# A change to a kernel

A Trainium2 kernel in raw Bass. Each change is traced through the code before it is run; then its result is given, and at the end why.

## The inputs

From the reference program:

~~~python
kernel_name = 'mk_adj_resnorm_d2_adj_r2_02f29c'
~~~

The reference program's inputs, by name, type and shape:

~~~text
x: float32 [4096, 256]
adj: float32 [4096, 4096]
L0_gnn_W: float32 [256, 256]
L0_gnn_b: float32 [256]
L1_gnn_ptr: int32 [33]
L1_gnn_Wq: float32 [256, 256]
L1_gnn_bq: float32 [256]
L1_gnn_Wk: float32 [256, 256]
L1_gnn_bk: float32 [256]
L1_gnn_Wv: float32 [256, 256]
L1_gnn_bv: float32 [256]
~~~

## The kernel

This version passes the check below. Parts that the changes do not touch are left out, as marked.

~~~python
import concourse.bass as bass
from concourse import mybir
from contextlib import ExitStack
def gnn_then_graph_attention(nc, x, adj, W0, b0, ptr, Wq, bq, Wk, bk, Wv, bv, out):
    F32, F32R, BF16, I32 = mybir.dt.float32, mybir.dt.float32r, mybir.dt.bfloat16, mybir.dt.int32
    ALU, ACT, AX = mybir.AluOpType, mybir.ActivationFunctionType, mybir.AxisListType
    P = 128
    N, F = x.shape
    NPTR = ptr.shape[0]
    GRAPH = 2048 // (NPTR - 1)
    KT = F // P
    RT = N // P
    ST = 8
    NS = RT // ST
    CW = 512
    NC = N // CW
    JT = CW // P
    SLOTS = 4
    DT = (NPTR - 1) * GRAPH // P
    DN = N - DT * P
    DC = DN // CW
    PAIRS = DT // 2
    assert DT == RT // 2 and 2 * GRAPH == P
    SCALE = float(F) ** -0.5
    EPS = 1e-5
    OUTSIDE = 1e30
    NEG = -1e6
    BLOCKS = (2, 3, 0, 1)
    adj_chunks = adj.rearrange("(s t p) (c w) -> s c p t w", t=ST, p=P, w=CW)
    x_tiles = x.rearrange("(t p) f -> p t f", p=P)
    out_tiles = out.rearrange("(t p) f -> t p f", p=P)
# ... lines 32 to 41 stand in the diff
    with ctx:
        def sem(name):
            return ctx.enter_context(nc.semaphore(name))
# ... lines 45 to 49 left out
        identb = sb("identb", [P, P], BF16)
        zerob = sb("zerob", [P, CW], BF16)
        degp = sb("degp", [P, RT, NS], F32)
        deg = sb("deg", [P, RT], F32)
        rdeg = sb("rdeg", [P, RT], F32)
        least = sb("least", [P, RT, NC], F32)
        zpart = sb("zpart", [P, RT, NC], F32)
        ebias = sb("ebias", [P, SLOTS, ST], F32)
# ... lines 58 to 70 left out
        ps = ctx.enter_context(nc.psum_tensor("ps", [P, 8, 512], F32))
# ... lines 72 to 74 left out
        adjb = sb1("adjb", [P, SLOTS, ST, CW], F32)
        anat = sb1("anat", [P, 2, ST, CW], BF16)
        at = sb1("at", [P, JT, ST * P], F32R)
# ... lines 78 to 129 left out
        again = adjb[:, 0, :, :].rearrange("p t w -> p (t w)").rearrange("p (t f) -> p t f", f=F)
# ... lines 131 to 141 left out
        same = sbg("same", [P, CW], F32)
# ... lines 143 to 168 left out
        lnt = sbl("lnt", [P, 6, RT], F32)
        lnb.close()
# ... lines 171 to 177 stand in the diff
        xt_done = sem("xt_done")
        xt_hi_ready = sem("xt_hi_ready")
        xt_lo_ready = sem("xt_lo_ready")
        hid_done = sem("hid_done")
        hsum_ready = sem("hsum_ready")
        hid_hi_ready = sem("hid_hi_ready")
        hid_lo_ready = sem("hid_lo_ready")
        slot_loaded = [sem(f"slot_loaded{q}") for q in range(SLOTS)]
        a_ready = sem("a_ready")
        a_used = sem("a_used")
        t_done = sem("t_done")
        at_ready = [sem(f"at_ready{j}") for j in range(JT)]
        mm_done = sem("mm_done")
        acc_free = sem("acc_free")
# ... lines 192 to 194 left out
        deg_ready = sem("deg_ready")
# ... lines 196 to 237 left out
        outside_cleared = sem("outside_cleared")
        masked = sem("masked")
        least_ready = sem("least_ready")
        ebias_ready = sem("ebias_ready")
        outside_done = sem("outside_done")
        again_loaded = sem("again_loaded")
# ... lines 244 to 246 left out
        d_res = sem("d_res")
        d_bn = sem("d_bn")
        pool_step = sem("pool_step")
# ... lines 250 to 256 stand in the diff
        vd_ps = sem("vd_ps")
        vd_hi_ready = sem("vd_hi_ready")
# ... lines 259 to 314 left out
        DG = DT // 4
# ... lines 316 to 319 left out
        def small_stat(name, u=None):
            at_ = 32 + 2 * ("mx", "t", "m", "bias", "dm", "out", "zs", "z", "rz").index(name)
            return tiny[:, at_:at_ + 2] if u is None else tiny[:, at_ + u:at_ + u + 1]
        rstd_d, shift_d = tiny[:, 50:66], tiny[:, 66:82]
        rstd_s, shift_s = tiny[:, 82:84], tiny[:, 84:86]
# ... lines 325 to 336 stand in the diff
                sp.dma_start(bq_in, bq.rearrange("(k p) -> p k", p=P)).then_inc(weights_loaded, 16)
                sp.dma_start(bk_in, bk.rearrange("(k p) -> p k", p=P)).then_inc(weights_loaded, 16)
                sp.dma_start(ptr_in, ptr[:, None]).then_inc(weights_loaded, 16)
            sp.dma_start(bvs[:], bv[None, :].to_broadcast((P, F))).then_inc(weights_loaded, 16)
            for s in range(NS):
                for n in range(NC):
                    k = NC * s + n
                    if k >= SLOTS:
                        before = divmod(k - SLOTS, NC)
                        sp.wait_ge(a_ready, k - SLOTS + 1)
                        if has_outside(*before):
                            sp.wait_ge(outside_done, outside_count(*before))
# ... lines 349 to 355 stand in the diff
                outside_all = outside_count(NS - 1, NC - 1)
                sp.wait_ge(outside_done, outside_all - 3)
                sp.dma_start(again, x_tiles[:, DT:RT, :]).then_inc(again_loaded, 16)
                sp.wait_ge(outside_done, outside_all - 2)
                sp.dma_start(xs_again[:], x_tiles[:, 0:DT, :]).then_inc(small_again_loaded, 16)
                sp.wait_ge(outside_done, outside_all)
                def load_dense(i, e):
                    sp.dma_start(adjd[:, e, :], adj_rows[i + DT, :, DT * P:N]).then_inc(adjd_loaded[e], 16)
# ... lines 364 to 389 left out
            with sp.Else():
                sp.wait_ge(mm_done, JT * NC * NS)
                sp.dma_start(xre[:], x_tiles).then_inc(xre_loaded, 16)
# ... lines 393 to 409 left out
        def _(pool):
            nc.gpsimd.memset(ident[:], 0.0).then_inc(ident_zeroed, 1)
            nc.gpsimd.memset(zerob[:], 0.0).then_inc(ident_zeroed, 1)
            nc.gpsimd.memset(ones_in, 1.0).then_inc(ones_ready, 1)
            nc.gpsimd.iota(ptr_want, pattern=[[0, 1]], base=0, channel_multiplier=GRAPH).then_inc(ones_ready, 1)
            pool.wait_ge(ident_zeroed, 2)
            nc.gpsimd.affine_select(out=ident[:], in_=ident[:], compare_op=ALU.not_equal, fill=1.0, base=0,
                                    pattern=[[-1, P]], channel_multiplier=1).then_inc(ident_ready, 1)
            nc.gpsimd.memset(least[:], OUTSIDE).then_inc(outside_cleared, 1)
            nc.gpsimd.memset(zpart[:], 0.0).then_inc(outside_cleared, 1)
            for q, value in enumerate((float(F // 4) ** 0.5, F * EPS, float(F) ** 0.5, -0.5)):
                last = nc.gpsimd.memset(consts[:, q, :], value)
# ... lines 422 to 435 stand in the diff
                pool.wait_ge(consts_ready, 1)
                half_d, f_eps, root_f, minus_half = (consts[:, q, :] for q in range(4))
                def reciprocal_std(group, par, n, stats, rstd, shift, ready):
                    d, v, mean = (q[:, 0:n] for q in scratch[par])
# ... lines 440 to 446 left out
                    tt(v, stats[:, :, 2], stats[:, :, 5], ALU.add)
                    link(tt(mean, stats[:, :, 1], stats[:, :, 4], ALU.add))
                    tt(d, d, half_d[:, 0:n], ALU.mult)
                    tt(v, v, f_eps[:, 0:n], ALU.add)
                    link(tt(mean, mean, minus_half[:, 0:n], ALU.mult))
                    link(tt(d, d, d, ALU.mult))
                    link(tt(v, v, d, ALU.add))
                    link(tt(rstd, v, minus_half[:, 0:n], ALU.pow))
                    link(tt(rstd, rstd, root_f[:, 0:n], ALU.mult))
                    tt(shift, mean, rstd, ALU.mult).then_inc(ready, 1)
                def mask_small(m):
                    pool.wait_ge(sadj_loaded, 32 * m + 32)
# ... lines 459 to 464 stand in the diff
                                   shift_d[:, 4 * g:4 * g + 4], d_rstd)
                pool.wait_ge(outside_done, outside_count(NS - 1, NC - 1))
                nc.gpsimd.memset(cross[:], 0.0).then_inc(cross_ready, 1)
                pool.wait_ge(cross_ready, 1)
                nc.gpsimd.memset(cross[0:GRAPH, :, GRAPH:P], -OUTSIDE)
                nc.gpsimd.memset(cross[GRAPH:P, :, 0:GRAPH], -OUTSIDE).then_inc(cross_ready, 1)
# ... lines 471 to 476 left out
                def results_std(m, group, par):
                    pool.wait_ge(bn_ready, 4 * m + 4)
                    reciprocal_std(group, par, 4, bn[:, 18:22, :], rstd_r, shift_r, rstd_ready)
# ... lines 480 to 487 left out
                with pool.Fori(1, PAIRS - 1) as m:
                    body(m)
# ... lines 490 to 495 stand in the diff
        @block.tensor
        def _(pe):
# ... lines 498 to 500 left out
            def product(out_, passes, stationary, moving):
                for i, (a, b, k) in enumerate(passes):
                    last = nc.tensor.matmul(out_, stationary(a, k), moving(b, k), start=(i == 0), stop=(i == len(passes) - 1))
# ... lines 504 to 511 stand in the diff
                    for q in range(4):
# ... lines 513 to 515 left out
            def hidden(g):
# ... lines 517 to 521 left out
                for q in range(4):
                    bank, col = hid_bank(g, q)
                    product(ps[:, bank, col:col + F], hi_lo_passes(((xT_hi, xT_lo), (w0_hi, w0_lo))),
                            lambda xt, k: xt[:, g % 2, k, q * P:(q + 1) * P],
                            lambda w, k: w[:, k, :]).then_inc(hid_done, 1)
            def weights():
# ... lines 528 to 531 left out
                for m in range(KT):
                    cols = slice(m * P, (m + 1) * P)
# ... lines 534 to 538 left out
                for m in range(KT):
                    cols = slice(m * P, (m + 1) * P)
# ... lines 541 to 556 left out
            def transposes(k, par, j):
                pe.wait_ge(a_ready, k + 1)
                for t in range(ST):
# ... lines 560 to 607 stand in the diff
                        for q in range(4):
                            last = nc.tensor.transpose(ps[:, 4 + 2 * (g % 2) + k, q * P:(q + 1) * P],
                                                       y[:, DT + 4 * g + q, k * P:(k + 1) * P], ident[:])
# ... lines 611 to 625 left out
                def dense_scores(m, e, first):
                    pe.wait_ge(t_lo, m + 1)
                    for c in range(DC):
# ... lines 629 to 635 left out
                        if first and not e:
                            pe.wait_ge(vd_free, DT - 3 + c)
# ... lines 638 to 691 left out
                def small_pv(m):
                    pe.wait_ge(spt_lo, m + 1)
                    for u in range(2):
                        cols = slice(u * P, (u + 1) * P)
# ... lines 696 to 821 left out
        def _(act):
# ... lines 823 to 825 left out
            nc.scalar.copy(identb[:], ident[:]).then_inc(identb_ready, 1)
            def xt_hi(g):
                for k in range(KT):
                    act.wait_ge(xt_done, 2 * g + k + 1)
                    if g >= 2:
                        act.wait_ge(hid_done, 4 * (g - 1))
# ... lines 832 to 844 left out
            def evacuate(s, n, j):
                k = NC * s + n
                act.wait_ge(t_done, JT * k + j + 1)
# ... lines 848 to 854 stand in the diff
                if tiles[0] == 0:
                    act.wait_ge(ebias_ready, outside_count(s, n))
                for t in tiles:
                    row = ST * BLOCKS[s] + t
                    w = adjb[:, n % SLOTS, t, :]
                    last = nc.scalar.activation(w, w, ACT.Exp, scale=2 * NEG,
# ... lines 861 to 870 stand in the diff
            act.wait_ge(outside_cleared, 2)
            for s in range(NS):
                for n in range(NC):
                    evacuate(s, n, 0)
                    outside(s, n, range(0, 3))
                    evacuate(s, n, 1)
                    if s >= 1 and n == 0:
                        evacuate(s, n, 2)
                        take_sums(s - 1)
                    outside(s, n, range(3, 6))
                    if not (s >= 1 and n == 0):
                        evacuate(s, n, 2)
                    outside(s, n, range(6, ST))
            act.wait_ge(branch_ready, 1)
            flag = act.value_load(irregular[0:1, 0:1], min_val=0, max_val=1)
            with act.If(flag == 0):
                def normalise_dense(g):
                    act.wait_ge(d_rstd, g + 1)
                    for q in range(4):
                        t = 4 * g + q
                        nc.scalar.activation(y[:, DT + t, :], y[:, DT + t, :], ACT.Identity, scale=rstd_d[:, t:t + 1],
                                             bias=shift_d[:, t:t + 1]).then_inc(d_x, 1)
# ... lines 893 to 910 left out
                def exp_dense(i, e, c):
                    if c == 0:
                        act.wait_ge(max_step, 3 * i + 3)
                    cols = scd[:, e, c * CW:(c + 1) * CW]
                    nc.scalar.activation(cols, cols, ACT.Exp, bias=dense_stat(e, "bias"),
                                         accum_out=dense_stat(e, "z4")[:, c:c + 1]).then_inc(probs, 1)
                def exp_outside(i, e):
                    nc.scalar.activation(dense_stat(e, "out"), dense_stat(e, "m"), ACT.Exp, scale=-1.0,
                                         bias=mout[:, bass.ds(i + DT, 1)]).then_inc(out_exp, 1)
# ... lines 920 to 941 left out
                def small_exp(m):
                    act.wait_ge(smax_step, 4 * m + 4)
                    for u in range(2):
                        nc.scalar.activation(sp_[:, u, :], sp_[:, u, :], ACT.Exp, scale=2.0, bias=small_stat("bias", u),
                                             accum_out=small_stat("zs", u)).then_inc(sprobs, 1)
# ... lines 947 to 953 left out
                def body(m, first=False, last=False):
# ... lines 955 to 976 left out
                    for c in range(DC):
                        exp_dense(2 * m + 1, 1, c)
                    exp_outside(2 * m + 1, 1)
                    pt_split(2 * m, 2)
# ... lines 981 to 990 stand in the diff
                value_dense(0)
                split_dense(2)
# ... lines 993 to 999 left out
                with act.Fori(1, PAIRS - 1) as m:
                    body(m)
                body(PAIRS - 1, last=True)
                for c in range(DC):
# ... lines 1004 to 1010 stand in the diff
                for m in range(KT):
                    act.wait_ge(xn_ready, RT)
# ... lines 1013 to 1021 left out
                with act.Fori(0, RT) as i:
# ... lines 1023 to 1027 left out
                    nc.scalar.activation(sc[:], sc[:], ACT.Exp, bias=stat[:, 0:1], accum_out=stat[:, 1:2]).then_inc(g_exp, 1)
                    for c in range(NC):
                        act.wait_ge(g_pt_ps, NC * i + c + 1)
                        nc.scalar.copy(pT[:, JT * c:JT * (c + 1), :], ps[:, c, :].rearrange("p (t w) -> p t w", w=P)).then_inc(g_pt, 1)
# ... lines 1032 to 1034 left out
        def _(dve):
            dve.wait_ge(w0_split, 1)
            nc.vector.tensor_tensor(w0_lo[:], w0f, w0_hi[:].bitcast(F32), ALU.subtract).then_inc(w0_split, 1)
            def xt_lo(g):
                for k in range(KT):
                    dve.wait_ge(xt_hi_ready, 2 * g + k + 1)
                    if g >= 2:
                        dve.wait_ge(hid_done, 4 * (g - 1))
                    nc.vector.tensor_tensor(xT_lo[:, g % 2, k, :], ps[:, 2 * (g % 2) + k, :],
                                            xT_hi[:, g % 2, k, :].bitcast(F32), ALU.subtract).then_inc(xt_lo_ready, 1)
            def weights_products_and_ptr():
                dve.wait_ge(weights_loaded, 16 * 7)
                dve.wait_ge(ones_ready, 2)
                nc.vector.tensor_tensor(bb_in, bq_in, bk_in, ALU.mult).then_inc(weights_products, 1)
# ... lines 1049 to 1053 left out
                nc.vector.tensor_tensor(ptr_d, ptr_f, ptr_f, ALU.mult).then_inc(ptr_far, 1)
            xt_lo(0)
            for g in range(RT // 4):
# ... lines 1057 to 1060 left out
                for h in range(2):
                    bank, _ = hid_bank(g, 2 * h)
                    dve.wait_ge(hid_done, 4 * g + 2 * h + 2)
                    if g >= 1:
                        dve.wait_ge(hid_lo_ready, 2 * g + h - 1)
                    nc.vector.tensor_tensor(hsum[:, 2 * h:2 * h + 2, :], ps[:, bank, :].rearrange("p (t f) -> p t f", f=F),
                                            b0b[:, None, :].to_broadcast((P, 2, F)), ALU.add).then_inc(hsum_ready, 1)
                for h in range(2):
                    t = 4 * g + 2 * h
# ... lines 1070 to 1075 stand in the diff
                                               g_hi[:, m, :].bitcast(F32), ALU.mult, ALU.subtract)
                nc.vector.tensor_tensor(wv_lo[:, m, 0:F], ps[:, 1, m * F:(m + 1) * F], wv_hi[:, m, 0:F].bitcast(F32), ALU.subtract)
            nc.vector.memset(wv_hi[:, :, F + 1].bitcast(F32), 0.0)
            nc.vector.memset(wv_lo[:, :, F + 1].bitcast(F32), 0.0)
            nc.vector.tensor_scalar(gv[:], wcols[:, 0:KT], 0.5, None, ALU.mult)
            nc.vector.tensor_scalar(bqbk[:], wcols[:, 4:5], 1.0, None, ALU.mult)
            nc.vector.tensor_scalar(irregular[:], ps[0:1, 2, 5:6], 1.0, None, ALU.min).then_inc(branch_ready, 1)
# ... lines 1083 to 1133 stand in the diff
                stt, tt, ts = nc.vector.scalar_tensor_tensor, nc.vector.tensor_tensor, nc.vector.tensor_scalar
                def dense_residual(g):
# ... lines 1136 to 1144 stand in the diff
                    for q in range(4):
                        t = 4 * g + q
                        ts(y[:, DT + t, :], y[:, DT + t, :], rstd_d[:, t:t + 1], shift_d[:, t:t + 1],
                           ALU.mult, ALU.add).then_inc(d_x_first, 1)
                def split_dense(g):
                    for k in range(KT):
                        dve.wait_ge(xd_hi_ready, 2 * g + k + 1)
                        cols = slice(g * CW, (g + 1) * CW)
                        tt(xd_lo[:, k, cols], ps[:, 4 + 2 * (g % 2) + k, :], xd_hi[:, k, cols].bitcast(F32),
                           ALU.subtract).then_inc(xd_lo_ready, 1)
                def value_dense(g):
                    for q in range(4):
# ... lines 1157 to 1159 left out
                        tt(cd[:, t:t + 1], ps[:, q, F:F + 1], bqbk[:], ALU.add).then_inc(vd_free, 1)
# ... lines 1161 to 1166 left out
                def make_scores(i, e, m, between=None):
                    dve.wait_ge(adjd_loaded[e], 16 * m + 16)
                    for c in range(DC):
                        cols = slice(c * CW, (c + 1) * CW)
                        dve.wait_ge(s_ps, 4 * i + c + 1)
                        nc.vector.memset(settled[:, c:c + 1], 0.0)
                        nc.vector.tensor_tensor_reduce(out=scd[:, e, cols], in0=ps[:, c, :], in1=adjd[:, e, cols], scale=2.0,
                                                       scalar=-3e38, op0=ALU.add, op1=ALU.max,
                                                       accum_out=dense_stat(e, "mx4")[:, c:c + 1]).then_inc(scores, 1)
# ... lines 1176 to 1179 left out
                    nc.vector.reduce_max(dense_stat(e, "mx"), dense_stat(e, "mx4"), AX.X).then_inc(max_step, 1)
                    dve.wait_ge(max_step, 3 * i + 1)
                    ts(dense_stat(e, "m"), dense_stat(e, "mx"), c_i, mout[:, bass.ds(i + DT, 1)], ALU.add, ALU.max).then_inc(max_step, 1)
# ... lines 1183 to 1187 left out
                def sums_dense(j, e):
                    dve.wait_ge(out_exp, j + 1)
                    nc.vector.reduce_sum(dense_stat(e, "zs"), dense_stat(e, "z4"), AX.X).then_inc(z_step, 1)
                    dve.wait_ge(z_step, 3 * j + 1)
                    stt(dense_stat(e, "z"), dense_stat(e, "out"), zout[:, bass.ds(j + DT, 1)], dense_stat(e, "zs"),
                        ALU.mult, ALU.add).then_inc(z_step, 1)
# ... lines 1194 to 1251 left out
                def finish_small(m):
                    dve.wait_ge(sout_exp, m + 1)
                    tt(small_stat("z"), small_stat("out"), zout[:, bass.ds(2 * m, 2)], ALU.mult).then_inc(sz_step, 1)
                    dve.wait_ge(sz_step, 3 * m + 1)
                    tt(small_stat("z"), small_stat("z"), small_stat("zs"), ALU.add).then_inc(sz_step, 1)
                    dve.wait_ge(sz_step, 3 * m + 2)
                    nc.vector.reciprocal(small_stat("rz"), small_stat("z")).then_inc(sz_step, 1)
                    dve.wait_ge(spv_done, m + 1)
                    dve.wait_ge(normed, 4 * m + 4)
                    for u in range(2):
                        stt(res[:, 2 + u, :], bvs[:], small_stat("zs", u), ps[:, 7, u * F:(u + 1) * F], ALU.mult, ALU.add).then_inc(res_s, 1)
                    dve.wait_ge(sz_step, 3 * m + 3)
                    dve.wait_ge(xs_kept, 2 * m + 2)
                    for u in range(2):
                        dve.wait_ge(res_s, 2 * m + u + 1)
                        stt(res[:, 2 + u, :], res[:, 2 + u, :], small_stat("rz", u), y[:, 2 * m + u, :], ALU.mult, ALU.add).then_inc(so_step, 1)
                def body(m, first=False, last=False):
# ... lines 1269 to 1290 left out
                        small_residual(m + 1)
                    split_pt(2 * m, 3)
# ... lines 1293 to 1315 stand in the diff
                ts(mout, lowest, 2 * NEG, None, ALU.mult).then_inc(mout_step, 1)
                tt(least[:], least[:], lowest[:, :, None].to_broadcast((P, RT, NC)), ALU.subtract).then_inc(mout_step, 1)
                dve.wait_ge(acc_free, 4 * NS)
                for j in range(JT):
                    dve.wait_ge(at_ready[j], NC * NS)
                nc.vector.reduce_sum(deg[:, 0:DT], degp[:, 0:DT, :], AX.X).then_inc(small_deg_ready, 1)
                dve.wait_ge(small_deg_ready, 1)
                nc.vector.reciprocal(rdeg[:, 0:DT], deg[:, 0:DT]).then_inc(small_deg_ready, 1)
# ... lines 1324 to 1330 left out
                tt(zpart[:], zpart[:], least[:], ALU.mult).then_inc(mout_step, 1)
                dve.wait_ge(mout_step, 4)
                nc.vector.reduce_sum(zout, zpart[:], AX.X).then_inc(mout_step, 1)
# ... lines 1334 to 1336 left out
                dve.wait_ge(vd_free, DT)
                dve.wait_ge(mout_step, 5)
                body(0, first=True)
                with dve.Fori(1, PAIRS - 1) as m:
# ... lines 1341 to 1343 left out
                for c in range(DC):
# ... lines 1345 to 1348 left out
            with dve.Else():
                evacuate(NS - 1, NC - 2)
                evacuate(NS - 1, NC - 1)
                for j in range(JT):
                    dve.wait_ge(at_ready[j], NC * NS)
                nc.vector.reduce_sum(deg[:], degp[:], AX.X).then_inc(deg_ready, 1)
# ... lines 1355 to 1361 stand in the diff
                    nc.vector.scalar_tensor_tensor(y[:, t, :], y[:, t, :], rdeg[:, bass.ds(t, 1)], xre[:, t, :],
                                                   ALU.mult, ALU.add).then_inc(y_raw, 1)
# ... lines 1364 to 1368 left out
                nc.vector.tensor_tensor(m2, bst[:, :, 2], bst[:, :, 5], ALU.add)
                nc.vector.tensor_tensor(mean, bst[:, :, 1], bst[:, :, 4], ALU.add).then_inc(ln, 1)
                dve.wait_ge(ln, 1)
                nc.vector.tensor_scalar(m2, m2, 1.0 / F, EPS, ALU.mult, ALU.add)
                nc.vector.tensor_scalar(mean, mean, 0.5, None, ALU.mult)
                nc.vector.scalar_tensor_tensor(d, d, 0.25, d, ALU.mult, ALU.mult).then_inc(ln, 1)
                dve.wait_ge(ln, 2)
                nc.vector.tensor_tensor(var, d, m2, ALU.add).then_inc(ln, 1)
                dve.wait_ge(std_ready, 1)
                nc.vector.reciprocal(rsd, sd).then_inc(ln, 1)
                dve.wait_ge(ln, 4)
                nc.vector.tensor_tensor(rsd, rsd, var, ALU.mult).then_inc(ln, 1)
                dve.wait_ge(ln, 5)
                nc.vector.tensor_tensor(rsd, rsd, sd, ALU.add).then_inc(ln, 1)
                dve.wait_ge(ln, 6)
                nc.vector.tensor_scalar(rsd, rsd, 0.5, None, ALU.mult).then_inc(ln, 1)
                dve.wait_ge(ln, 7)
                nc.vector.reciprocal(rsd, rsd).then_inc(ln, 1)
                dve.wait_ge(ln, 8)
                with dve.Fori(0, RT) as t:
                    nc.vector.tensor_scalar(y[:, t, :], y[:, t, :], lnt[:, 4, bass.ds(t, 1)], lnt[:, 5, bass.ds(t, 1)],
                                            ALU.subtract, ALU.mult).then_inc(xn_ready, 1)
                dve.wait_ge(g_loaded, 16 * 7)
                dve.wait_ge(xn_ready, RT)
                nc.vector.tensor_tensor(bkc2[:], bqc[:], bkc[:], ALU.mult).then_inc(g_bb, 1)
# ... lines 1394 to 1403 left out
                for t in range(RT):
                    dve.wait_ge(g_v_ps, t + 1)
                    nc.vector.tensor_tensor(v[:, t, :], ps[:, 2 + t % 2, 0:F + 1], gbv[:], ALU.add).then_inc(g_v, 1)
# ... lines 1407 to 1413 left out
                with dve.Fori(0, RT) as i:
# ... lines 1415 to 1421 left out
                    for c in range(NC):
                        cols = slice(c * CW, (c + 1) * CW)
# ... lines 1424 to 1462 left out
~~~

## The check

Each version is built for the chip and then run in the instruction-level simulator with its race detector on. The run must end, and the outputs must be finite and agree with the reference within bounds. A version can fail by a data race, a semaphore race, a deadlock, NaN or inf, wrong values, a read of memory that it has not written, or a refusal by the build. The simulator fills memory that was never written with NaN and refuses most reads of bytes that still belong to an earlier tile. The race detector takes semaphore waits and drains, with what follows from them, as order. Queue order serves between TensorE's matmuls and transposes, except in the row-tile case below; on another engine it does not order a compute instruction's write after an earlier compute instruction's read, whatever the distance. It also counts as data races, when nothing orders them, two engines on one PSUM bank and 32-partition quadrant, reads included; two matmuls from different row tiles of one tiling mode into one bank and quadrant; and two Pool instructions in which different Q7 cores both read or both write the same 16 partitions, the cores being counted from each operand's start partition. A wait on an engine's compute instruction covers its earlier compute instructions. Most reads of SBUF or PSUM bytes last written under another tensor's name are refused, padding included.

## Change 1, to the kernel above

~~~diff
--- before.py
+++ after.py
@@ -32,10 +32,10 @@
     out_pairs = out.rearrange("(m e p) f -> m p e f", e=2, p=P)
     adj_rows = adj.rearrange("(t p) j -> t p j", p=P)
     adj_blocks = adj.rearrange("(t p) (u q) -> t u p q", p=P, q=P)
-    def column_chunk(s, n):
-        return (n + (2 if isinstance(s, int) and BLOCKS[s] == 1 else 0)) & (NC - 1)
+    def column_chunk(n):
+        return (n + NC - DC) & (NC - 1)
     def has_outside(s, n):
-        return BLOCKS[s] < 2 or n < NC - DC
+        return BLOCKS[s] < 2 or n >= DC
     def outside_count(s, n):
         return sum(has_outside(a, b) for a in range(NS) for b in range(NC) if (a, b) <= (s, n))
     ctx = ExitStack()
@@ -171,7 +171,7 @@
         ident_ready = sem("ident_ready")
         identb_ready = sem("identb_ready")
         ident_zeroed = sem("ident_zeroed")
-        x_loaded = [sem(f"x_loaded{q}") for q in range(4)]
+        x_loaded = [sem(f"x_loaded{q}") for q in range(5)]
         w0_loaded = sem("w0_loaded")
         w0_hi_ready = sem("w0_hi_ready")
         w0_split = sem("w0_split")
@@ -250,7 +250,11 @@
         d_rstd = sem("d_rstd")
         d_x_first = sem("d_x_first")
         d_x = sem("d_x")
+        dense_deg_ready = sem("dense_deg_ready")
         small_deg_ready = sem("small_deg_ready")
+        sums_done = sem("sums_done")
+        d_res_pool = sem("d_res_pool")
+        d_scaled = sem("d_scaled")
         xd_ps = sem("xd_ps")
         xd_hi_ready = sem("xd_hi_ready")
         xd_lo_ready = sem("xd_lo_ready")
@@ -325,12 +329,13 @@
         rstd_r, shift_r = tiny[:, 86:90], tiny[:, 90:94]
         scratch = [[tiny[:, 94 + 12 * par + 4 * q:98 + 12 * par + 4 * q] for q in range(3)] for par in range(2)]
         mout, zout, cd, cs, lowest = rowc[:, 0:RT], rowc[:, RT:2 * RT], rowc[:, 64:80], rowc[:, 80:82], rowc[:, 96:96 + RT]
+        x_parts = ((0, 1), (1, 2), (2, 4), (4, 6), (6, 8))
         @block.sync
         def _(sp):
             sp.dma_start(w0f, W0.rearrange("(k p) f -> p k f", p=P)).then_inc(w0_loaded, 16)
             sp.dma_start(b0b, b0[None, :].to_broadcast((P, F))).then_inc(w0_loaded, 16)
-            for q in range(4):
-                sp.dma_start(y[:, ST * q:ST * (q + 1), :], x_tiles[:, ST * q:ST * (q + 1), :]).then_inc(x_loaded[q], 16)
+            for q, (a, z) in enumerate(x_parts):
+                sp.dma_start(y[:, 4 * a:4 * z, :], x_tiles[:, 4 * a:4 * z, :]).then_inc(x_loaded[q], 16)
             for w, dram in ((wq_in, Wq), (wk_in, Wk), (wv_in, Wv)):
                 sp.dma_start(w, dram.rearrange("(k p) f -> p k f", p=P)).then_inc(weights_loaded, 16)
             with nc.allow_non_contiguous_dma("short columns"):
@@ -349,7 +354,7 @@
                     if k == SLOTS - 1:
                         sp.wait_ge(weights_split, 2)
                         sp.wait_ge(branch_ready, 1)
-                    sp.dma_start(adjb[:, n % SLOTS], adj_chunks[BLOCKS[s], column_chunk(s, n)]).then_inc(slot_loaded[n % SLOTS], 16)
+                    sp.dma_start(adjb[:, n % SLOTS], adj_chunks[BLOCKS[s], column_chunk(n)]).then_inc(slot_loaded[n % SLOTS], 16)
             sp.wait_ge(branch_ready, 1)
             flag = sp.value_load(irregular[0:1, 0:1], min_val=0, max_val=1)
             with sp.If(flag == 0):
@@ -422,14 +427,17 @@
             last.then_inc(consts_ready, 1)
             pool.wait_ge(slot_loaded[0], 16)
             nc.gpsimd.tensor_scalar(anat[:, 0], adjb[:, 0], 0.0, 1.0, ALU.is_equal, ALU.is_lt).then_inc(a_ready, 1)
-            for s in (BLOCKS.index(0), BLOCKS.index(1)):
-                for n in range(2):
-                    pool.wait_ge(a_ready, NC * s + n + 1)
-                    for h in range(2):
-                        rows, w = slice(h * GRAPH, (h + 1) * GRAPH), adjb[h * GRAPH:(h + 1) * GRAPH, n]
-                        for q in range(JT):
-                            last = nc.gpsimd.memset(w[:, JT * n + q, q * P + h * GRAPH:q * P + (h + 1) * GRAPH], OUTSIDE)
-                    last.then_inc(masked, 1)
+            def mask_diagonal(i):
+                s, n = BLOCKS.index(i // 2), DC + i
+                pool.wait_ge(a_ready, NC * s + n + 1)
+                for h in range(2):
+                    rows = slice(h * GRAPH, (h + 1) * GRAPH)
+                    for q in range(JT):
+                        cols = slice(q * P + h * GRAPH, q * P + (h + 1) * GRAPH)
+                        last = nc.gpsimd.memset(adjb[rows, n % SLOTS, JT * (i % 2) + q, cols], OUTSIDE)
+                last.then_inc(masked, 1)
+            for i in range(3):
+                mask_diagonal(i)
             pool.wait_ge(branch_ready, 1)
             flag = pool.value_load(irregular[0:1, 0:1], min_val=0, max_val=1)
             with pool.If(flag == 0):
@@ -459,6 +467,15 @@
                     if not (isinstance(m, int) and m == 0):
                         pool.wait_ge(sscores, m)
                     nc.gpsimd.tensor_tensor(sadjm[:], sadj[:], cross[:], ALU.add).then_inc(sadj_masked, 1)
+                pool.wait_ge(dense_deg_ready, 2)
+                pool.wait_ge(again_loaded, 16)
+                for t in range(8):
+                    if t == 4:
+                        mask_diagonal(3)
+                    y_t = y[:, DT + t, :]
+                    nc.gpsimd.tensor_scalar(y_t, y_t, rdeg[:, DT + t:DT + t + 1], None, ALU.mult).then_inc(d_scaled, 1)
+                    pool.wait_ge(d_scaled, t + 1)
+                    nc.gpsimd.tensor_tensor(y_t, y_t, again[:, t, :], ALU.add).then_inc(d_res_pool, 1)
                 for g in range(DG):
                     pool.wait_ge(d_bn, 4 * g + 4)
                     reciprocal_std(g, g % 2, 4, bn[:, 4 * g:4 * g + 4, :], rstd_d[:, 4 * g:4 * g + 4],
@@ -490,6 +507,7 @@
                 body(PAIRS - 1, last=True)
                 results_std(PAIRS - 1, DG + 2 * PAIRS - 1, 1)
             with pool.Else():
+                mask_diagonal(3)
                 pool.wait_ge(xn_ready, RT)
                 nc.gpsimd.memset(ones[:], 1.0).then_inc(g_ones, 1)
                 nc.gpsimd.iota(iota[0:NPTR, :], pattern=[[1, N]], base=0, channel_multiplier=0).then_inc(g_iota, 1)
@@ -504,8 +522,9 @@
                 return last
             pe.wait_ge(ident_ready, 1)
             def transpose_x(g):
-                if g % 2 == 0:
-                    pe.wait_ge(x_loaded[g // 2], 16)
+                for q, (a, _) in enumerate(x_parts):
+                    if a == g:
+                        pe.wait_ge(x_loaded[q], 16)
                 if g >= 2:
                     pe.wait_ge(xt_lo_ready, 2 * (g - 1))
                 for k in range(KT):
@@ -560,48 +579,57 @@
                     last = nc.tensor.transpose(ps[:, 4 + j, :].bitcast(BF16)[:, t * P:(t + 1) * P],
                                                anat[:, par, t, j * P:(j + 1) * P], identb[:])
                 last.then_inc(t_done, 1)
-            def products(k, c, j):
+            def clear_sums(bank):
+                nc.tensor.matmul(ps[:, bank, :], identb[:], zerob[:], start=True, stop=True, skip_group_check=True)
+            def products(k, c, j, clear=None, done=False):
                 pe.wait_ge(at_ready[j], k + 1)
                 for t in range(ST):
+                    if clear and t % 2 == 0:
+                        clear(t // 2)
                     for half in range(2):
                         last = nc.tensor.matmul(ps[:, t // 2, (t % 2) * F:(t % 2 + 1) * F],
                                                 at[:, j, t * P:(t + 1) * P],
                                                 hid[:, JT * c + j, half * F:(half + 1) * F],
                                                 start=False, stop=False, skip_group_check=True)
+                    if done and t in (1, 3, 5):
+                        last.then_inc(sums_done, 1)
                 last.then_inc(mm_done, 1)
-            def clear_sums():
-                for b in range(4):
-                    nc.tensor.matmul(ps[:, b, :], identb[:], zerob[:], start=True, stop=True, skip_group_check=True)
-            def chunk(s, n, par, ahead=True):
+            def chunk(s, n, par, ahead=True, clear=None, done=False):
                 for j in range(JT):
-                    products(NC * s + n, column_chunk(s, n), j)
+                    products(NC * s + n, column_chunk(n), j, clear=clear if j == 0 else None,
+                             done=done and j == JT - 1)
                     if ahead:
                         transposes(NC * s + n + 1, 1 - par, j)
             for j in range(JT):
                 transposes(0, 0, j)
             pe.wait_ge(weights_split, 2)
-            clear_sums()
             pe.wait_ge(hid_lo_ready, RT // 2)
-            with pe.Fori(0, NS - 1) as s:
-                with pe.Fori(0, NC, 2) as n:
+            def row_block(s, clear, last=False):
+                chunk(s, 0, 0, clear=clear)
+                chunk(s, 1, 1)
+                with pe.Fori(2, NC - 2, 2) as n:
                     chunk(s, n, 0)
                     chunk(s, n + 1, 1)
-                pe.wait_ge(acc_free, 4 * (s + 1))
-                clear_sums()
-            with pe.Fori(0, NC - 2, 2) as n:
-                chunk(NS - 1, n, 0)
-                chunk(NS - 1, n + 1, 1)
-            chunk(NS - 1, NC - 2, 0)
-            chunk(NS - 1, NC - 1, 1, ahead=False)
+                chunk(s, NC - 2, 0)
+                chunk(s, NC - 1, 1, ahead=not last, done=True)
+            def clear_after(s):
+                def clear(bank):
+                    pe.wait_ge(acc_free, 4 * s - 3 + bank)
+                    clear_sums(bank)
+                return clear
+            row_block(0, clear_sums)
+            with pe.Fori(1, NS - 1) as s:
+                row_block(s, clear_after(s))
+            row_block(NS - 1, clear_after(NS - 1), last=True)
             pe.wait_ge(branch_ready, 1)
             flag = pe.value_load(irregular[0:1, 0:1], min_val=0, max_val=1)
             with pe.If(flag == 0):
                 dense_x = (xd_hi, xd_lo)
                 def transpose_dense(g):
-                    if g < 2:
+                    if g < 3:
                         pe.wait_ge(d_x_first, 4 * g + 4)
                     else:
-                        pe.wait_ge(d_x, 4 * g - 4)
+                        pe.wait_ge(d_x, 4)
                     for k in range(KT):
                         if g >= 2:
                             pe.wait_ge(xd_lo_ready, 2 * (g - 2) + k + 1)
@@ -848,7 +876,7 @@
                 if k >= 1:
                     act.wait_ge(mm_done, JT * (k - 1) + j + 1)
                 nc.scalar.activation(at[:, j, :], ps[:, 4 + j, :].bitcast(BF16), ACT.Copy,
-                                     accum_out=degp[:, JT * column_chunk(s, n) + j, s:s + 1]).then_inc(at_ready[j], 1)
+                                     accum_out=degp[:, JT * column_chunk(n) + j, s:s + 1]).then_inc(at_ready[j], 1)
             def outside(s, n, tiles):
                 if not has_outside(s, n):
                     return
@@ -861,10 +889,13 @@
                                                 bias=ebias[:, n % SLOTS, t:t + 1], accum_out=zpart[:, row, n:n + 1])
                 if tiles[-1] == ST - 1:
                     last.then_inc(outside_done, 1)
-            def take_sums(s):
-                act.wait_ge(mm_done, JT * NC * (s + 1))
+            def take_sums(s, banks=range(4)):
                 row = ST * BLOCKS[s]
-                for b in (0, 2):
+                for b in banks:
+                    if b < 3:
+                        act.wait_ge(sums_done, 3 * s + b + 1)
+                    else:
+                        act.wait_ge(mm_done, JT * NC * (s + 1))
                     nc.scalar.copy(y[:, row + 2 * b:row + 2 * b + 2, :],
                                    ps[:, b, :].rearrange("p (t f) -> p t f", f=F)).then_inc(acc_free, 1)
             act.wait_ge(hid_done, RT)
@@ -981,10 +1012,9 @@
                     small_exp(m)
                     pt_split(2 * m, 3)
                     small_pt_split(m)
+                take_sums(NS - 1, (0, 2))
                 split_dense(0)
-                take_sums(NS - 1)
                 split_dense(1)
-                normalise_dense(2)
                 normalise_dense(3)
                 act.wait_ge(mout_step, 3)
                 nc.scalar.activation(least[:], least[:], ACT.Exp, scale=2 * NEG).then_inc(mout_exp, 1)
@@ -1004,7 +1034,7 @@
                     pt_split(2 * PAIRS - 1, c)
                 normalise_results(PAIRS - 1)
             with act.Else():
-                take_sums(NS - 1)
+                take_sums(NS - 1, (0, 2))
                 act.wait_ge(ln, 3)
                 nc.scalar.activation(lnt[:, 3, :], lnt[:, 2, :], ACT.Sqrt).then_inc(std_ready, 1)
                 act.wait_ge(g_wps, 1)
@@ -1070,6 +1100,43 @@
                     dve.wait_ge(hid_hi_ready, 2 * g + h + 1)
                     nc.vector.tensor_tensor(hid[:, t:t + 2, F:2 * F], hsum[:, 2 * h:2 * h + 2, :],
                                             hid[:, t:t + 2, 0:F].bitcast(F32), ALU.subtract).then_inc(hid_lo_ready, 1)
+            def make_a(s, n):
+                k = NC * s + n
+                dve.wait_ge(slot_loaded[n % SLOTS], 16 * (k // SLOTS + 1))
+                if k == 1:
+                    dve.wait_ge(a_ready, 1)
+                if k >= 2:
+                    dve.wait_ge(t_done, JT * (k - 1))
+                nc.vector.tensor_scalar(anat[:, n % 2], adjb[:, n % SLOTS], 0.0, None, ALU.not_equal).then_inc(a_ready, 1)
+            def outside(s, n):
+                if not has_outside(s, n):
+                    return
+                if BLOCKS[s] < 2 and column_chunk(n) // 2 == BLOCKS[s]:
+                    dve.wait_ge(masked, column_chunk(n) + 1)
+                rows = slice(ST * BLOCKS[s], ST * (BLOCKS[s] + 1))
+                nc.vector.tensor_reduce(least[:, rows, n], adjb[:, n % SLOTS], AX.X, ALU.min).then_inc(least_ready, 1)
+                dve.wait_ge(least_ready, outside_count(s, n))
+                nc.vector.tensor_scalar(ebias[:, n % SLOTS, :], least[:, rows, n], -2 * NEG, None, ALU.mult).then_inc(ebias_ready, 1)
+            def evacuate(s, n):
+                k, j = NC * s + n, JT - 1
+                dve.wait_ge(t_done, JT * k + j + 1)
+                if k >= 1:
+                    dve.wait_ge(mm_done, JT * (k - 1) + j + 1)
+                nc.vector.tensor_scalar(at[:, j, :], ps[:, 4 + j, :].bitcast(BF16), 1.0, None, ALU.mult, ALU.add,
+                                        accum_out=degp[:, JT * column_chunk(n) + j, s:s + 1]).then_inc(at_ready[j], 1)
+            def take_last_sums():
+                row = ST * BLOCKS[NS - 1]
+                for b in (1, 3):
+                    if b == 1:
+                        dve.wait_ge(sums_done, 3 * NS - 1)
+                    else:
+                        dve.wait_ge(mm_done, JT * NC * NS)
+                    nc.vector.tensor_copy(y[:, row + 2 * b:row + 2 * b + 2, :],
+                                          ps[:, b, :].rearrange("p (t f) -> p t f", f=F)).then_inc(acc_free, 1)
+            dve.wait_ge(hid_done, RT)
+            dve.wait_ge(hid_lo_ready, RT // 2)
+            dve.wait_ge(outside_cleared, 2)
+            make_a(0, 1)
             dve.wait_ge(weights_hi, 1)
             for m in range(KT):
                 nc.vector.scalar_tensor_tensor(g_lo[:, m, :], ps[:, 0, m * F:(m + 1) * F], SCALE / 2,
@@ -1083,51 +1150,19 @@
             nc.vector.tensor_copy(wv_hi[:, :, F], wcols[:, KT:2 * KT]).then_inc(weights_split, 1)
             dve.wait_ge(weights_split, 1)
             nc.vector.tensor_tensor(wv_lo[:, :, F], wcols[:, KT:2 * KT], wv_hi[:, :, F].bitcast(F32), ALU.subtract).then_inc(weights_split, 1)
-            def make_a(s, n):
-                k = NC * s + n
-                dve.wait_ge(slot_loaded[n % SLOTS], 16 * (k // SLOTS + 1))
-                if k == 1:
-                    dve.wait_ge(a_ready, 1)
-                if k >= 2:
-                    dve.wait_ge(t_done, JT * (k - 1))
-                nc.vector.tensor_scalar(anat[:, n % 2], adjb[:, n % SLOTS], 0.0, None, ALU.not_equal).then_inc(a_ready, 1)
-            def outside(s, n):
-                if not has_outside(s, n):
-                    return
-                if BLOCKS[s] < 2 and n < 2:
-                    dve.wait_ge(masked, 2 * (s - BLOCKS.index(0)) + n + 1)
-                rows = slice(ST * BLOCKS[s], ST * (BLOCKS[s] + 1))
-                nc.vector.tensor_reduce(least[:, rows, n], adjb[:, n % SLOTS], AX.X, ALU.min).then_inc(least_ready, 1)
-                dve.wait_ge(least_ready, outside_count(s, n))
-                nc.vector.tensor_scalar(ebias[:, n % SLOTS, :], least[:, rows, n], -2 * NEG, None, ALU.mult).then_inc(ebias_ready, 1)
-            def evacuate(s, n):
-                k, j = NC * s + n, JT - 1
-                dve.wait_ge(t_done, JT * k + j + 1)
-                if k >= 1:
-                    dve.wait_ge(mm_done, JT * (k - 1) + j + 1)
-                nc.vector.tensor_scalar(at[:, j, :], ps[:, 4 + j, :].bitcast(BF16), 1.0, None, ALU.mult, ALU.add,
-                                        accum_out=degp[:, JT * column_chunk(s, n) + j, s:s + 1]).then_inc(at_ready[j], 1)
-            def take_sums(s):
-                dve.wait_ge(mm_done, JT * NC * (s + 1))
-                row = ST * BLOCKS[s]
-                for b in (1, 3):
-                    nc.vector.tensor_copy(y[:, row + 2 * b:row + 2 * b + 2, :],
-                                          ps[:, b, :].rearrange("p (t f) -> p t f", f=F)).then_inc(acc_free, 1)
-            dve.wait_ge(outside_cleared, 2)
             for s in range(NS):
                 for n in range(NC):
                     k = NC * s + n
                     if k >= 2:
                         evacuate(*divmod(k - 2, NC))
-                    if s >= 1 and n == 2:
-                        take_sums(s - 1)
-                    if k >= 1:
                         make_a(s, n)
-                    if k == 1:
-                        dve.wait_ge(slot_loaded[0], 16)
-                        outside(0, 0)
-                    if k >= 1:
-                        outside(s, n)
+                    if k == NC * (NS - 1) + DC + 2:
+                        for j in range(JT):
+                            dve.wait_ge(at_ready[j], k - 2)
+                        nc.vector.reduce_sum(deg[:, DT:RT], degp[:, DT:RT, :], AX.X).then_inc(dense_deg_ready, 1)
+                        dve.wait_ge(dense_deg_ready, 1)
+                        nc.vector.reciprocal(rdeg[:, DT:RT], deg[:, DT:RT]).then_inc(dense_deg_ready, 1)
+                    outside(s, n)
             dve.wait_ge(branch_ready, 1)
             flag = dve.value_load(irregular[0:1, 0:1], min_val=0, max_val=1)
             with dve.If(flag == 0):
@@ -1136,9 +1171,13 @@
                     for q in range(4):
                         t = DT + 4 * g + q
                         stt(y[:, t, :], y[:, t, :], rdeg[:, t:t + 1], again[:, 4 * g + q, :], ALU.mult, ALU.add).then_inc(d_res, 1)
+                def dense_stats(g):
                     for q in range(4):
                         t = 4 * g + q
-                        dve.wait_ge(d_res, t + 1)
+                        if g < 2:
+                            dve.wait_ge(d_res_pool, t + 1)
+                        else:
+                            dve.wait_ge(d_res, t - 7)
                         nc.vector.bn_stats(bn[:, t, :], y[:, DT + t, :]).then_inc(d_bn, 1)
                 def normalise_dense(g):
                     dve.wait_ge(d_rstd, g + 1)
@@ -1293,23 +1332,21 @@
                     small_split_pt(m)
                     sums_dense(2 * m, 0)
                     finish_dense(2 * m, 0)
-                for j in range(JT):
-                    dve.wait_ge(at_ready[j], NC * NS - 2)
-                nc.vector.reduce_sum(deg[:, DT:RT], degp[:, DT:RT, :], AX.X).then_inc(deg_ready, 1)
-                dve.wait_ge(deg_ready, 1)
-                nc.vector.reciprocal(rdeg[:, DT:RT], deg[:, DT:RT]).then_inc(deg_ready, 1)
-                dve.wait_ge(deg_ready, 2)
+                dve.wait_ge(dense_deg_ready, 2)
                 dve.wait_ge(again_loaded, 16)
                 evacuate(NS - 1, NC - 2)
-                dense_residual(0)
-                dense_residual(1)
+                dense_stats(0)
+                dense_stats(1)
+                dense_residual(2)
+                dense_stats(2)
                 normalise_dense(0)
                 evacuate(NS - 1, NC - 1)
-                dense_residual(2)
                 normalise_dense(1)
                 dense_residual(3)
+                dense_stats(3)
+                normalise_dense(2)
+                take_last_sums()
                 split_dense(0)
-                take_sums(NS - 1)
                 split_dense(1)
                 nc.vector.tensor_reduce(lowest, least[:], AX.X, ALU.min).then_inc(mout_step, 1)
                 dve.wait_ge(mout_step, 1)
@@ -1355,7 +1392,7 @@
                 dve.wait_ge(deg_ready, 1)
                 nc.vector.reciprocal(rdeg[:], deg[:]).then_inc(deg_ready, 1)
                 dve.wait_ge(deg_ready, 2)
-                take_sums(NS - 1)
+                take_last_sums()
                 dve.wait_ge(acc_free, 4 * NS)
                 dve.wait_ge(xre_loaded, 16)
                 with dve.Fori(0, RT) as t:
~~~

### Trace

1. The hunks, in order.
- `column_chunk(n)` becomes `(n + NC - DC) & (NC - 1)`; `has_outside` uses `n >= DC`.
- `x_loaded` grows to 5; new semaphores `dense_deg_ready`, `sums_done`, `d_res_pool`, `d_scaled`; `x_parts` splits the load of `y`.
- SP loads `adjb` slots by the new chunk order.
- Pool: `mask_diagonal(i)` writes `adjb`, increments `masked`; a new residual loop on `y[:, DT + t]` reads `rdeg` and `again`.
- PE: `transpose_x` waits; per-bank `clear_sums` inside `products`; `sums_done`; `row_block`; `transpose_dense` waits.
- ACT: `take_sums` covers banks 0 to 3 and is moved in the If arm; `normalise_dense(2)` is removed.
- DVE: helpers moved; `make_a(0, 1)` is early; `take_last_sums`; the dense degree is summed in the loop; `dense_stats`; the `k == 1` block is removed.

2. Constants. `2 * GRAPH == P` gives GRAPH = 64, NPTR - 1 = 32, DT = 16, RT = 32, N = 4096. NS = 4, NC = 8, JT = 4, DN = 2048, DC = 4. Two F-wide rows fill a 512-column bank, so F = 256.

3. Chunk order. `column_chunk(n)` = (n + 4) & 7: n = 0..3 gives columns 4..7 (dense), n = 4..7 gives 0..3. For s = 0, 1 (BLOCKS 2, 3) the outside chunks are columns 0..3, hence `n >= DC`, which agrees. `outside_count`: (0,4..7) = 1..4, (1,4..7) = 5..8, (2,0..7) = 9..16, (3,0..7) = 17..24.

4. The removed `dve.wait_ge(slot_loaded[0], 16)` with `outside(0, 0)`: `has_outside(0, 0)` is now false, so DVE reads no slot 0 at k = 0. Every later `outside` follows its own `make_a`, which waits `slot_loaded`. `a_ready`: Pool gives 1, `make_a(0, 1)` waits for 1 and gives 2, then k ≥ 2 in order.

5. `mask_diagonal`. i = 0: s = 2, n = 4, k = 20, column chunk 0, tiles 0..3 of block 0. i = 1: k = 21, chunk 1, tiles 4..7. i = 2: s = 3, n = 6, k = 30, chunk 2, tiles 0..3 of block 1 (global 8..11, columns 1024..1535). i = 3: k = 31, chunk 3, slot 3. DVE waits `masked` ≥ chunk + 1 = 1, 2, 3, 4 at the same k. Each memset follows `a_ready` ≥ k + 1. The geometry closes.

6. Can `mask_diagonal(3)` deadlock behind the residual loop? It sits at `t == 4`, after `again_loaded`. `again` waits `outside_done` ≥ 24 - 3 = 21, chunk (3,4), k = 28, slot 0, which is the slot `again` aliases. That needs nothing of `masked` = 4. SP issues it after load k = 31, which waits `a_ready` ≥ 28 and `outside_done` ≥ 20. DVE blocks only at `outside(3, 7)`. ACT at k = 29 needs `mm_done` of k = 28 and `ebias_ready` 22, both earlier. No cycle forms.

7. `sums_done` and `acc_free`. In the last chunk's j = 3, `sums_done` rises at t = 1, 3, 5 (banks 0, 1, 2), three per block; bank 3 uses `mm_done`. ACT waits `3s + b + 1`. The Trainium skill, "TensorE: Matmul & The Clock Gate", states that matmuls complete in program order, so the count covers the bank. ACT alone raises `acc_free` 4 per block for s = 0..2. `clear_after(1)` waits 1, 2, 3, 4 for banks 0..3; s = 3 waits 9..12. ACT's `evacuate(s,0,2)` needs `mm_done` of k - 1 only, so it precedes `take_sums` without a cycle. The last block raises 13..16 from two engines; the printed waits are at 16.

8. Dense degree. At k = 30, `dve.wait_ge(at_ready[j], 28)` covers chunks 0..27; the last dense-column chunk is k = 27. All four `degp` entries of rows 16..31 are written. `rdeg[:, DT:RT]` is ready at `dense_deg_ready` = 2. DVE's reads of `y[:, 16:32]` follow ACT's `take_sums(0)`, `(1)` through `at_ready[0..2]` ≥ 28, and Pool inherits this via `dense_deg_ready`.

9. The Pool residual. t = 0: `tensor_scalar` in place on `y[:, 16]`, `wait_ge(d_scaled, 1)`, then `tensor_tensor` with `again[:, 0]`. All operands are SBUF and start at partition 0, so each core keeps its own 16 partitions. `dense_stats(0)`, `(1)` wait `d_res_pool` 1..8; groups 2 and 3 wait `d_res` `t - 7` = 1..8. The counts agree.

10. Does `mask_diagonal(3)` collide with its new neighbours on Pool? Its memsets have `rows` = `slice(0, 64)` for h = 0 and `slice(64, 128)` for h = 1. The check counts cores from each operand's start partition. An operand starting at 64 puts cores 0..3 on partitions 64..127. The neighbour before is `tensor_tensor(y_t, y_t, again[:, 3, :])`, where cores 4..7 write partitions 64..127. Between them stands only `pool.wait_ge(a_ready, 32)`. That count comes from `make_a(3, 7)`, which depends on `slot_loaded[3]` and `t_done`, none of which follows `d_res_pool` = 4. `wait_ge(d_scaled, 4)` covers the t = 3 `tensor_scalar` but not the `tensor_tensor` after it. So different cores write the same 16 partitions with no order.

11. The neighbour after. At t = 4 `tensor_scalar(y_t, ...)` follows the last h = 1 memset directly; no `pool.wait_ge(masked, 4)` stands there. Cores 4..7 write partitions 64..127 while cores 0..3 of the memset write the same partitions. The Trainium skill, "GPSIMD Engine Reference", states that consecutive Pool instructions are no barrier between cores. The bytes differ (`adjb` slot 3 against `y`), but the check's rule names partitions, not bytes. In the old order the masks neighboured only each other, with h = 0 on partitions 0..63 and h = 1 on 64..127, each always on cores 0..3. The same gap opens for `mask_diagonal(2)` only in part: `dense_deg_ready` = 2 comes before DVE's `masked` ≥ 3 wait, so it does not order the memsets; `again_loaded` follows `outside_done` 21 and does not either. The t = 0 `tensor_scalar` is thus unordered against the i = 2 memsets as well.

12. Remaining places. `x_parts` starts 0, 1, 2, 4, 6 cover tiles 0..31, each waited at its first group. `d_x_first` reaches 12 from DVE groups 0..2; `d_x` reaches 4 from ACT group 3. ACT's early `take_sums(3, (0, 2))` reads banks 0 and 2 after `sums_done` 10 and 12, while PE works in higher banks. The first clear of banks 0..3 still follows `weights_split` ≥ 2. `make_a(0, 1)` writes `anat[:, 1]` after `hid_lo_ready` ≥ 16; its aliases are in lines left out.

13. Weighing. Counts, masks and PSUM order close. The open finding is steps 10 and 11: memsets starting at partition 64 stand unordered beside full-width Pool writes in the `flag == 0` arm. It holds on every schedule of that arm and should be met at t = 0, before any output. A data race among Q7 cores is forecast.

Verdict before the run: it fails with a data race (chance of passing: 24 in 100).

### Result

The version failed with a data race.

~~~text
RaceCondition: Serialization hazard (Pool instruction with Q7 core 0 writing SBUF partitions 64-79 then Pool instruction with Q7 core 4 writing SBUF partitions 64-79): the earlier instruction is Pool instruction #41 and engine Pool is only synchronized with Pool instructions through #33 when the current instruction issues; two Q7 cores both reading, or both writing, the same 16 SBUF partitions at the same time can corrupt data and hang the Pool engine (seen on trn2 hardware). Make the Pool engine wait for the earlier instruction's completion before it issues the current one.
Earlier instruction:
I-356 :  PL Memset out=[dt.float32@adjb_set+1058752:[[16384, 64], [1, 64]]] mode=Const constant=1900671690  update:S[masked]++1
Current instruction:
I-372 :  PL TensorScalarPtr wait:S[again_loaded]>=16 out=[dt.float32@y_set+4096:[[8192, 128], [1, 256]]] in=[dt.float32@y_set+4096:[[8192, 128], [1, 256]], dt.float32@rdeg_set+16:[[32, 128], [1, 1]]] op0=AluOpType.mult reverse0=False op1=AluOpType.bypass reverse1=False apply_transpose=False is_tensor_scalar_addr=False is_scalar_tensor_tensor=False is_tensor_tensor_scan=False negate_second_output=False  update:S[d_scaled]++1
~~~

## Trying a fix

Step 11 found it: Memset I-356 (#41) ends `mask_diagonal(2)`, and I-372 is the t = 0 `tensor_scalar`; Pool is synchronized only through #33. A repair needs `masked` at 3, plus step 10's `d_res_pool` at 4 and step 11's `masked` at 4 around `mask_diagonal(3)`.

~~~diff
--- before.py
+++ after.py
@@ -470,7 +470,10 @@
                 pool.wait_ge(dense_deg_ready, 2)
                 pool.wait_ge(again_loaded, 16)
+                pool.wait_ge(masked, 3)
                 for t in range(8):
                     if t == 4:
+                        pool.wait_ge(d_res_pool, 4)
                         mask_diagonal(3)
+                        pool.wait_ge(masked, 4)
                     y_t = y[:, DT + t, :]
                     nc.gpsimd.tensor_scalar(y_t, y_t, rdeg[:, DT + t:DT + t + 1], None, ALU.mult).then_inc(d_scaled, 1)
~~~

Each new wait counts increments of earlier Pool instructions only, so none can close a cycle. `masked` reaches 3 with the last memset of i = 2 and 4 with that of i = 3; `d_res_pool` reaches 4 at t = 3. A wait covers Pool's earlier instructions, so all three borders close. The Else arm already waits `xn_ready`. The remaining risk is a second fault that this one hid, such as an alias or a count in left-out lines. Chance of passing: 82 in 100.

The patched version passed the check.

The run confirms the three waits under the check, not on a chip. They cure the fault: each is a completion wait between Pool writes whose cores differ on partitions 64–127. They give up the overlap of cores at those borders, and keep the change. The two waits around `mask_diagonal(3)` were not run apart from the first. The Else arm needs none: `xn_ready` follows DVE's wait for `masked` 4.

## Why change 1 failed

The rule comes from the check: two Pool instructions in which different Q7 cores both read or both write the same 16 partitions need the earlier one's completion ordered before the later one; here both write. In the kernel before the change no residual loop stood behind the masks. Pool's next full-width work in the `flag == 0` arm waited on `d_bn`, which DVE raises after its last `masked` wait.

The message says that the overlap can corrupt data and hang the Pool engine, as seen on trn2 hardware. The Trainium skill, "GPSIMD Engine Reference", confirms that consecutive Pool instructions are no barrier.

The trace in hindsight. The forecast was right. Step 11 decided it: it found the i = 2 memsets unordered against the t = 0 `tensor_scalar`, and step 13 placed the failure at t = 0, as the message confirms. The second fault, in steps 10 and 11 on both sides of `mask_diagonal(3)` at `t == 4`, is closed in the patched version by waits on `d_res_pool` 4 and `masked` 4; that it fails alone was not run. Step 11 says too much of the old order: the masks did not neighbour only each other, since the full-width `tensor_scalar` into `anat[:, 0]` came before them, ordered by DVE's later `a_ready` increments, and the work behind `d_bn` came after them. The trace did not examine the Else arm, where `xn_ready` already supplies the order. Step 12 left the aliases of `anat[:, 1]` to left-out lines; the simulator pass closes that doubt for the check only.

To carry over. When a change brings together Pool instructions whose operands start at different partitions, look for 16 partitions that different cores both read or both write. For each such pair with no Pool drain between the two, on both sides and in both branch arms, follow the waits between the two back to a count raised by the earlier instruction or by a Pool compute instruction after it. A wait on another engine's count helps only if that increment itself follows such a count, directly or through other engines.
